# A change to a kernel

A Trainium2 kernel in raw Bass. Each change is traced through the code before it is run; then its result is given, and at the end why.

## The inputs

From the reference program:

~~~python
kernel_name = 'mk_adj_ffn_d2_adj_r2_eb9c73'
~~~

The reference program's inputs, by name, type and shape:

~~~text
x: float32 [4096, 128]
adj: float32 [4096, 4096]
L0_gnn_W: float32 [128, 128]
L0_gnn_b: float32 [128]
L0_ffn_W_in: float32 [128, 644]
L0_ffn_conv_w: float32 [384, 4]
L0_ffn_conv_b: float32 [384]
L0_ffn_dt_bias: float32 [4]
L0_ffn_A_log: float32 [4]
L0_ffn_D: float32 [4]
L0_ffn_norm_w: float32 [256]
L0_ffn_W_out: float32 [256, 128]
L0_ffn_W_lin: float32 [128, 128]
L0_ffn_b_lin: float32 [128]
L1_gnn_x2: float32 [4096, 128]
L1_gnn_eps1: float32 [1]
L1_gnn_eps2: float32 [1]
L1_gnn_W1: float32 [3, 128, 128]
L1_gnn_b1: float32 [3, 128]
L1_gnn_W2: float32 [3, 128, 128]
L1_gnn_b2: float32 [3, 128]
L1_gnn_Wm: float32 [128, 256]
L1_gnn_bm: float32 [128]
L1_ffn_Wr: float32 [128, 8]
L1_ffn_br: float32 [8]
L1_ffn_W1: float32 [8, 128, 128]
L1_ffn_b1: float32 [8, 128]
L1_ffn_g1: float32 [8, 128]
L1_ffn_be1: float32 [8, 128]
L1_ffn_m1: float32 [8, 128]
L1_ffn_v1: float32 [8, 128]
L1_ffn_W2: float32 [8, 128, 128]
L1_ffn_b2: float32 [8, 128]
L1_ffn_g2: float32 [8, 128]
L1_ffn_be2: float32 [8, 128]
L1_ffn_m2: float32 [8, 128]
L1_ffn_v2: float32 [8, 128]
L1_ffn_Wo: float32 [8, 128, 128]
L1_ffn_bo: float32 [8, 128]
~~~

## The kernel

This version passes the check below. Parts that the changes do not touch are left out, as marked.

~~~python
from contextlib import ExitStack
import concourse.bass as bass
from concourse import mybir
ALU = mybir.AluOpType
ACT = mybir.ActivationFunctionType
AX_X = mybir.AxisListType.X
F32 = mybir.dt.float32
F16 = mybir.dt.float16
BF16 = mybir.dt.bfloat16
T = 4096
D = 128
P = 128
NT = T // P
BT = 512
NB = T // BT
C = BT // P
GJ = 2
G = NT // GJ
SLOTS = 8
NBUF = 4
DI, DS, NH, HD = 256, 64, 4, 64
# ... lines 22 to 33 stand in the diff
    ("ident", P), ("barred", P), ("last", P), ("ones", P),
    ("g0_b", D), ("bm", D), ("b_lin", D), ("br", E),
    ("conv_w", 3 * TAPS), ("conv_b", 3), ("skip", 2), ("norm_w", 2), ("eps1", 1), ("eps2", 1),
    ("mlp1_b", 3), ("mlp2_b", 3),
# ... lines 38 to 49 left out
def ts(i, n):
    return bass.ts(i, n)
def wait(eng, sem, value):
    if isinstance(value, int) and value <= 0:
        return
    eng.wait_ge(sem, value)
def build(nc, x_in, x2_in, adj_in, par_in, out):
    with ExitStack() as ctx:
        def sb(name, shape):
            return ctx.enter_context(nc.sbuf_tensor(name, shape, F32))
        def sbt(name, shape, dtype):
            return ctx.enter_context(nc.sbuf_tensor(name, shape, dtype))
        def bank(name):
            return ctx.enter_context(nc.psum_tensor(name, [P, BT], F32))
        def sem(name):
            return ctx.enter_context(nc.semaphore(name))
        par = sb("par", [P, PARAMS])
# ... lines 67 to 72 stand in the diff
        dis = sb("dis", [P, NT])
        stats = sb("stats", [P, C, 6])
# ... lines 75 to 78 left out
        neg_half = sb("neg_half", [P, 2 * E])
        xhat = sb("xhat", [P, C, D])
# ... lines 81 to 88 stand in the diff
        gain = sb("gain", [P, 2])
        hid = [wide[:, i] for i in range(3)]
# ... lines 91 to 102 left out
        dt_row = wide[0:NH, 6]
        da_row = sb("da_row", [NH, BT])
        mid = sbt("mid", [NH, BT], BF16)
        rows = sbt("rows", [P, BT], BF16)
        pick = sbt("pick", [P, NH, P], BF16)
# ... lines 108 to 121 stand in the diff
        ssq = sb("ssq", [P, C])
        msq = sb("msq", [P, C])
        rms = sb("rms", [P, C])
        state = sb("state", [DS, DI])
# ... lines 126 to 132 stand in the diff
            a, b = COL[name]
            return par[0:rows, a + lo:(a + hi if hi is not None else b)]
# ... lines 135 to 143 stand in the diff
        b2, b3, b4, b5, b6, b7 = (bank(f"b{i}_ps") for i in range(2, 8))
        ident = pc("ident")
        par_loaded = sem("par_loaded")
        experts_loaded = sem("experts_loaded")
# ... lines 148 to 163 stand in the diff
        prep_dve = sem("prep_dve")
# ... lines 165 to 171 stand in the diff
                  "x2 x1b st_ps stmul st fhi flo").split()
        p1 = {n: sem("p1_" + n) for n in names1}
        names2 = ("z_sb mlp_ps h mg_ps xm x3 xt_ps xt_sb xt_hi xt_lo gl_ps lg mx sub ex sum rcp gate gt_ps gt_sb gb_ps gb "
                  "w1_ps h1 w2_ps h2 wo_ps acc").split()
        p2 = {n: sem("p2_" + n) for n in names2}
# ... lines 177 to 185 left out
        def counted(ph, b, q, kinds):
            before = sum(NB * sum(k in kinds for k in KINDS[i]) for i in range(ph))
            return before + b * sum(k in kinds for k in KINDS[ph]) + sum(k in kinds for k in KINDS[ph][:q + 1])
        def strip_loaded(ph, b, q):
            return 16 * ((ph * NB + b) * (G // SLOTS) + q // SLOTS + 1)
        def wait_strip_freed(eng, ph, b, q):
            kind = KINDS[ph][q]
            if kind == "F":
# ... lines 194 to 225 stand in the diff
                        wait_strip_freed(sp, ph, b, q - SLOTS)
                    elif not isinstance(b, int) or b > 0:
                        wait_strip_freed(sp, ph, b - 1, q + G - SLOTS)
# ... lines 229 to 239 stand in the diff
                    load(ph, b)
        @block.tensor
        def _(pe):
            def mm(o, l, r, start=True, stop=True, **k):
                return nc.tensor.matmul(o, l, r, start=start, stop=stop, **k)
            def adjacency(ph, b, lo, hi, stationary, halved, free_sem):
                for q in range(lo, hi):
                    if q == 0:
                        wait(pe, free_sem, b)
                    split = KINDS[ph][q] != "F"
                    if split:
                        wait(pe, lo_done[KINDS[ph][q]], counted(ph, b, q, KINDS[ph][q]))
                    else:
                        wait(pe, adj_loaded[q % SLOTS], strip_loaded(ph, b, q))
                    for j in range(GJ):
                        i = q * GJ + j
                        first, last = i == 0, i == NT - 1
# ... lines 257 to 263 stand in the diff
                    ins.then_inc(split_used if split else adj_used, 1)
            def transposes(src, dst, n, done):
# ... lines 266 to 322 stand in the diff
            pe.wait_ge(prep_pool, 8)
            def chunk_scores(a, c):
# ... lines 325 to 332 left out
                nc.tensor.transpose(b4[:, DI:DI + DS], bs[:, cc], pc("ident", 0, DS, rows=DS)).then_inc(p1["xT_ps"], 1)
# ... lines 334 to 338 left out
                for h in range(NH):
                    mm(b5[:, h * P:(h + 1) * P], pick[:, h, :], rows[:, cc], start=False, stop=False, skip_group_check=True)
                    ins = mm(b5[:, h * P:(h + 1) * P], rows[:, cc], unpick[:, h, :], start=False, stop=(h == NH - 1),
# ... lines 342 to 345 left out
            def chunk_outputs(a, c):
# ... lines 347 to 360 left out
                for h in range(NH):
                    ins = mm(b6[:, h * HD:(h + 1) * HD], decay[i][:, h, :], xdt[i][:, h * HD:(h + 1) * HD],
# ... lines 363 to 378 left out
            def iter1(b, here, before):
# ... lines 380 to 398 left out
                if before:
# ... lines 400 to 409 left out
                    for c in range(C):
                        bk = (b6, b7)[c // 2]
                        ins = mm(bk[:, c % 2 * DI:(c % 2 + 1) * DI], xhat_t[:, c * P:(c + 1) * P], pc("w_in", 0, DI))
# ... lines 413 to 415 left out
                if before:
# ... lines 417 to 419 left out
                    for k, src in enumerate((acum, dt_row[:])):
                        for c in range(C):
                            ins = nc.tensor.transpose(b5[:, (k * C + c) * NH:(k * C + c + 1) * NH],
# ... lines 423 to 430 left out
                for step in range(C + 3):
                    if before:
# ... lines 433 to 437 left out
                            chunk_turn(a, step - 2)
                        if step < C:
# ... lines 440 to 446 stand in the diff
            iter1(NB, False, True)
            pe.wait_ge(p1["flo"], NB)
            pe.wait_ge(p1["x2"], C * NB)
# ... lines 450 to 465 left out
            def expert_out(a, e):
# ... lines 467 to 469 left out
                for c in range(C):
                    ins = mm(b7[:, c * D:(c + 1) * D], h2[e % 2][:, c * P:(c + 1) * P], pc("ewo", e * D, (e + 1) * D))
                ins.then_inc(p2["wo_ps"], 1)
            def iter2(b, here, before):
# ... lines 474 to 481 left out
                if before:
# ... lines 483 to 489 left out
                    for c in range(C):
                        ins = mm(b3[:, c * D:(c + 1) * D], hid[2][:, c * P:(c + 1) * P], pc("wm", 0, D))
# ... lines 492 to 498 left out
                    for c in range(C):
                        ins = mm(b3[:, c * E:(c + 1) * E], xhat_t[:, c * P:(c + 1) * P], pc("wr"))
                    ins.then_inc(p2["gl_ps"], 1)
                    fill(1)
                    for e in range(E + 2):
# ... lines 504 to 507 left out
                        if e == 2:
                            wait(pe, p2["gate"], b)
                            for c in range(C):
                                ins = nc.tensor.transpose(b3[0:E, c * P:(c + 1) * P], gate[:, c, :], ident)
                            ins.then_inc(p2["gt_ps"], 1)
                        if e == 3:
                            wait(pe, p2["gt_sb"], b)
                            for c in range(C):
                                ins = mm(b3[:, c * D:(c + 1) * D], gate_t[:, c * P:(c + 1) * P], pc("bo", rows=E))
# ... lines 517 to 526 left out
            with pe.Fori(2, NB) as b:
                iter2(b, True, True)
            iter2(NB, False, True)
        @block.scalar
        def _(act):
# ... lines 532 to 584 stand in the diff
                A(feat16[:, ts(a, C), 0, :], fresh[:], ACT.Copy).then_inc(p1["fhi"], 1)
            def iter1(b, here, upcoming):
# ... lines 587 to 589 left out
                wait(act, split_used, block_done(1, a))
                wait(act, p1["zt_ps"], a)
                if isinstance(b, int) and b == 1:
                    wait(act, p0["mlp_ps"], 3 * NB)
                A(z_t[:], acc_ps[:], ACT.Copy).then_inc(p1["z_sb"], 1)
# ... lines 595 to 636 left out
                for step in range(C + 2):
# ... lines 638 to 648 left out
                    if step >= 2:
# ... lines 650 to 653 left out
                        A(y_t[i][:], y2[i][:], ACT.Square, accum_out=ssq[:, c:c + 1]).then_inc(p1["ssq"], 1)
                        wait(act, p1["yT_ps"], n + 1)
                        wait(act, p1["ssq"], n + 1)
                        A(y_t[i][:], b7[:, 0:DI], ACT.Copy).then_inc(p1["yT"], 1)
                    hi(min(at[step] + 2, G), min(at[step + 1] + 2, G))
                    if step == C:
# ... lines 660 to 667 stand in the diff
                iter1(b, (1, b), (1, b + 1))
            iter1(NB - 1, (1, NB - 1), (2, 0))
            iter1(NB, (2, 0), (2, 1))
            next_halves(NB - 1)
            def iter2(b, here, upcoming):
# ... lines 673 to 676 left out
                wait(act, split_used, block_done(2, a))
                wait(act, p2["mlp_ps"], 3 * a)
# ... lines 679 to 715 left out
        def _(dve):
            V = nc.vector
            def norm_stats(n, tile):
                norm_sums(n, tile)
                norm_aggregate(n)
# ... lines 721 to 725 left out
            def norm_aggregate(n):
                wait(dve, ln_norm, 4 * n)
# ... lines 728 to 731 left out
            def norm_apply(n, tile, dst):
                wait(dve, ln_rstd, n + 1)
                for c in range(C):
# ... lines 735 to 755 stand in the diff
                    V.tensor_scalar(skip_d[:, k, :], ident, pc("skip", k, k + 1), None, ALU.mult).then_inc(prep_dve, 1)
                dve.wait_ge(prep_pe, 1)
                for k in range(2):
                    V.tensor_scalar(w_ol[:, k, :], b6[:, k * P:(k + 1) * P], pc("norm_w", k, k + 1), None, ALU.mult).then_inc(prep_dve, 1)
                V.memset(rows[:], 0.0).then_inc(rows_set, 1)
                V.tensor_copy(pick[:], pc("pick").unsqueeze(2).broadcast_to([P, NH, P])).then_inc(rows_set, 1)
                V.tensor_scalar(unpick[:], pc("pick").unsqueeze(2).broadcast_to([P, NH, P]), -1.0, None, ALU.mult).then_inc(rows_set, 1)
                V.tensor_copy(ident16[:], ident).then_inc(rows_set, 1)
                V.tensor_copy(barred[:], pc("barred")).then_inc(rows_set, 1)
            def rows4(ap):
# ... lines 766 to 819 stand in the diff
                wait(dve, ln_norm, 4 * (NB + 2 * a + 2))
                wait(dve, p1["fhi"], a + 1)
                V.tensor_tensor(feat16[:, ts(a, C), 1, :], fresh[:], feat16[:, ts(a, C), 0, :], ALU.subtract).then_inc(p1["flo"], 1)
            def iter1(b, here, upcoming):
# ... lines 824 to 828 left out
                if late:
                    wait(dve, p1["x2"], C * a)
# ... lines 831 to 870 left out
                            V.tensor_tensor_scan(acum[:, cc], pc("ones", rows=NH), da_row[:, cc], 0.0, ALU.mult, ALU.add).then_inc(p1["scan"], 1)
# ... lines 872 to 899 left out
                for step in range(C + 3):
# ... lines 901 to 915 left out
                    if step < C:
# ... lines 917 to 919 left out
                        V.tensor_tensor(decay[i][:], decay[i][:], b2[:, 0:P].unsqueeze(1).broadcast_to([P, NH, P]), ALU.mult).then_inc(p1["m"], 1)
                    if step == C + 2:
                        make_lo(dve, "V", *upcoming, 0, 2)
                    if step >= 3:
# ... lines 924 to 927 left out
                        V.scalar_tensor_tensor(out=x[:, t0 + c, :], in0=tr_ps[:, 0:D], scalar=rms[:, c:c + 1], in1=x[:, t0 + c, :],
                                               op0=ALU.mult, op1=ALU.add).then_inc(p1["x2"], 1)
                    if step == 1:
# ... lines 931 to 938 stand in the diff
            iter1(NB - 1, (1, NB - 1), (2, 0))
            iter1(NB, (2, 0), (2, 1))
            n = 3 * NB - 1
            dve.wait_ge(p1["x2"], C * NB)
# ... lines 943 to 1007 left out
        def _(pool):
            Q = nc.gpsimd
            def norm_rstd(n):
                wait(pool, ln_aggr, 4 * n + 4)
                wait(pool, ln_rstd, n)
                hold(Q)
                Q.tensor_scalar(var[:], mv[:, :, 1], LN_EPS, None, ALU.add).then_inc(ln_var, 1)
                wait(pool, ln_var, n + 1)
                Q.tensor_tensor(rstd[:], var[:], neg_half[:, 0:C], ALU.pow).then_inc(ln_rstd, 1)
# ... lines 1017 to 1035 left out
            def degrees(a):
                wait(pool, p0["deg"], a + 1)
                d = p0["dis"]
                hold(Q)
                Q.tensor_scalar(dg[:, 0, :], deg[:], 0.0, None, ALU.is_equal).then_inc(d, 1)
                wait(pool, d, 5 * a + 1)
                Q.tensor_tensor(dg[:, 1, :], deg[:], dg[:, 0, :], ALU.add).then_inc(d, 1)
                Q.tensor_scalar(dg[:, 3, :], dg[:, 0, :], -1.0, 1.0, ALU.mult, ALU.add).then_inc(d, 1)
                wait(pool, d, 5 * a + 3)
                Q.tensor_tensor(dg[:, 2, :], dg[:, 1, :], neg_half[:, 0:C], ALU.pow).then_inc(d, 1)
                wait(pool, d, 5 * a + 4)
                Q.tensor_tensor(dis[:, ts(a, C)], dg[:, 2, :], dg[:, 3, :], ALU.mult).then_inc(d, 1)
            def own_share(a):
                tb = ts(a, C)
                wait(pool, p0["s32"], 4 * a + 4)
                wait(pool, p0["sx"], 2 * a)
                hold(Q)
                Q.tensor_tensor(decay[1][:], fresh[:], dis[:, tb].unsqueeze(2).broadcast_to([P, C, D]), ALU.mult).then_inc(p0["sx"], 1)
# ... lines 1054 to 1079 stand in the diff
                    norm_rstd(NB + 2 * a - 1)
                norm_rstd(NB + 2 * a)
                make_lo(pool, "Q", *here, LEAD, 8)
                tb = ts(a, C)
                wait(pool, ln_norm, 4 * (NB + 2 * a + 1))
                hold(Q)
                Q.tensor_tensor(x[:, tb, :], x[:, tb, :], pc("b_lin").unsqueeze(1).broadcast_to([P, C, D]), ALU.add).then_inc(p1["x1b"], 1)
                make_lo(pool, "Q", *here, 8, 12)
                for step in range(C + 2):
# ... lines 1089 to 1108 left out
                    if step >= 2:
# ... lines 1110 to 1113 left out
                        Q.tensor_scalar(msq[:, c:c + 1], ssq[:, c:c + 1], 1.0 / DI, RMS_EPS, ALU.mult, ALU.add).then_inc(p1["rv"], 1)
                        wait(pool, p1["rv"], n + 1)
                        wait(pool, p1["x2"], C * a)
# ... lines 1117 to 1124 stand in the diff
            iter1(NB - 1, (1, NB - 1), (2, 0))
            iter1(NB, (2, 0), None)
            norm_rstd(3 * NB - 1)
            make_lo(pool, "Q", 2, 0, 12, G)
# ... lines 1129 to 1152 left out
def kernel(**inputs):
# ... lines 1154 to 1167 left out
    for part in range(3):
# ... lines 1169 to 1191 left out
    put("mlp2_w", v["L1_gnn_W2"].transpose(2, 0, 1).reshape(D, 3 * D))
    put("wm", v["L1_gnn_Wm"].reshape(D, 2, D).transpose(2, 1, 0).reshape(D, 2 * D))
    put("wr", v["L1_ffn_Wr"])
    put("ew1", v["L1_ffn_W1"].transpose(1, 0, 2).reshape(D, E * D))
# ... lines 1196 to 1202 stand in the diff
    args = [nc.dram_tensor(n, a.shape, mybir.dt.from_np(a.dtype), kind="ExternalInput").ap() for n, a in arrays.items()]
    res = nc.dram_tensor("out_dram", (NB, P, C, D), F32, kind="ExternalOutput").ap()
# ... lines 1205 to 1207 left out
~~~

## The check

Each version is built for the chip and then run in the instruction-level simulator with its race detector on. The run must end, and the outputs must be finite and agree with the reference within bounds. A version can fail by a data race, a semaphore race, a deadlock, NaN or inf, wrong values, a read of memory that it has not written, or a refusal by the build. The simulator fills memory that was never written with NaN and refuses most reads of bytes that still belong to an earlier tile.

## Change 1, to the kernel above

~~~diff
--- before.py
+++ after.py
@@ -22,12 +22,12 @@
 TAPS = 4
 E = 8
 LN_EPS, RMS_EPS, BN_EPS = 1e-5, 1e-5, 1e-3
-KINDS = ["FQ" * 8, "FVFQFQFQFQFVFVFV", "VVQVVVQVQVQVVVQV"]
+KINDS = ["V" * 16, "FVFQFQFQFQFVFVFV", "VVQVVVQVQVQVVVQV"]
 CHUNK_FILL = (1, 0, 1, 1, 1, 1, 0)
 EXPERT_FILL = (0, 1, 1, 0, 1, 0, 1, 1, 1, 0)
-SUMS = G // 2
 EARLY = G - 2
 LEAD = 4
+NBUF0, LEAD0 = 8, 6
 SPLITS = [sum(k != "F" for k in kinds) for kinds in KINDS]
 assert all(n % NBUF == 0 for n in SPLITS) and all(k[-1] != "F" for k in KINDS)
 _WIDTHS = [
@@ -67,6 +67,7 @@
         ring = sb("ring", [P, SLOTS, GJ, BT])
         x = sb("x", [P, NT, D])
         halves = sbt("halves", [P, NBUF, 2, GJ, BT], F16)
+        union = sb("union", [P, 4, GJ * BT])
         sup = sb("sup", [P, NT, D])
         feat = sb("feat", [P, NT, D])
         side = sb("side", [P, NT, D])
@@ -81,8 +82,12 @@
         xhat_t = sb("xhat_t", [P, BT])
         z_t = sb("z_t", [P, BT])
         xt16 = sbt("xt16", [P, 2, BT], F16)
-        work = sb("work", [P, 7, BT])
-        part, pair, colsum = [work[:, 2 * k:2 * k + 2] for k in range(2)], work[:, 4:6], work[:, 6]
+        work = union[:, 0:3].rearrange("p a (b t) -> p (a b) t", b=2)
+        spans = union[:, 3]
+        halves0 = union[:].bitcast(F16).rearrange("p n (k j t) -> p n k j t", k=2, j=GJ)
+        colsum = sb("colsum", [P, BT])
+        ones16 = sbt("ones16", [P, 32], F16)
+        share = sb("share", [P, 1])
         wide = sb("wide", [P, 7, BT])
         deg = sb("deg", [P, C])
         dg = sb("dg", [P, 4, C])
@@ -108,14 +113,14 @@
         unpick = sbt("unpick", [P, NH, P], BF16)
         ident16 = sbt("ident16", [P, P], BF16)
         barred = sbt("barred", [P, P], BF16)
-        acum = work[0:NH, 6]
+        acum = colsum[0:NH, :]
         cols = sb("cols", [P, 2, C, NH])
         dec = sb("dec", [P, 3, C * NH])
         dece = sb("dece", [P, 3, C * NH])
         decay = [sb(f"decay{i}", [P, NH, P]) for i in range(2)]
         xt = [sb(f"xt{i}", [P, DI + DS]) for i in range(2)]
-        xdt = [sb(f"xdt{i}", [P, DI]) for i in range(2)]
-        xdd = [sb(f"xdd{i}", [P, DI]) for i in range(2)]
+        xdt = [spans[:, i * DI:(i + 1) * DI] for i in range(2)]
+        xdd = [spans[:, (2 + i) * DI:(3 + i) * DI] for i in range(2)]
         y = [sb(f"y{i}", [P, DI]) for i in range(2)]
         y2 = [sb(f"y2{i}", [P, DI]) for i in range(2)]
         y_t = [sb(f"y_t{i}", [P, DI]) for i in range(2)]
@@ -126,7 +131,7 @@
         lg = sb("lg", [P, 3, C, E])
         red = sb("red", [P, 3, C])
         gate = sb("gate", [P, C, E])
-        gate_t = work[0:E, 6]
+        gate_t = colsum[0:E, :]
         h1 = [wide[:, 3 + i] for i in range(2)]
         h2 = [wide[:, 5 + i] for i in range(2)]
         def pc(name, lo=0, hi=None, rows=P):
@@ -135,9 +140,9 @@
         def as_halves(t):
             return t[:].bitcast(F16).rearrange("p t (k d) -> p t k d", k=2)
         sup16, feat16 = as_halves(sup), as_halves(feat)
+        x2_stage = side
         ew1_stage = side[:, NT - E:, :]
         ew1_16 = pc("ew1").bitcast(F16).rearrange("p (e k d) -> p e k d", e=E, k=2)
-        x2_stage = wide[:, 0:4].rearrange("p a (b j d) -> p (a b) j d", b=2, j=GJ)
         fresh = decay[0]
         acc_ps = bank("acc_ps")
         tr_ps = bank("tr_ps")
@@ -148,16 +153,15 @@
         ew1_split = sem("ew1_split")
         x_loaded = sem("x_loaded")
         x_rest_loaded = sem("x_rest_loaded")
-        x2_loaded = sem("x2_loaded")
-        x2_odd_loaded = sem("x2_odd_loaded")
-        x2_split = sem("x2_split")
+        x2_loaded = [sem(f"x2_loaded{k}") for k in range(4)]
+        x2_hi = sem("x2_hi")
+        x2_lo = sem("x2_lo")
         rows_set = sem("rows_set")
         adj_loaded = [sem(f"adj_loaded{q}") for q in range(SLOTS)]
         adj_used = sem("adj_used")
         split_used = sem("split_used")
         hi_done = sem("hi_done")
         lo_done = {"V": sem("lo_done_v"), "Q": sem("lo_done_q")}
-        adj_summed = sem("adj_summed")
         out_stored = sem("out_stored")
         consts_set = sem("consts_set")
         prep_pe = sem("prep_pe")
@@ -165,7 +169,7 @@
         prep_act = sem("prep_act")
         prep_pool = sem("prep_pool")
         ln_stats, ln_aggr, ln_var, ln_rstd, ln_norm = (sem(n) for n in ("ln_stats", "ln_aggr", "ln_var", "ln_rstd", "ln_norm"))
-        names0 = "xt_ps deg_ps sup_ps mlp_ps mg_ps z_sb xt_sb h part colsum sup deg mg dis s32 shi slo sx sf".split()
+        names0 = "acc xt_ps deg_ps sup_ps mlp_ps mg_ps z_sb xt_sb h colsum sup deg mg dis s32 shi slo sx sf".split()
         p0 = {n: sem("p0_" + n) for n in names0}
         names1 = ("z_sb zt_ps x1 xt_ps xt_sb proj_ps zp_ps xbc dtact dtexp dtln dtrow scan zs conv carry act cols_ps cols "
                   "end_ps dec dece xT_ps xT rb_ps ee gt_ps m rest mid rows xdt xdd y_ps y0 y y2 ssq rv rms yT_ps yT o_ps "
@@ -194,32 +198,33 @@
                 wait(eng, adj_used, counted(ph, b, q, "F"))
             else:
                 wait(eng, lo_done[kind], counted(ph, b, q, kind))
-            if ph == 0:
-                wait(eng, adj_summed, G // 2 * b + q // 2 + 1)
         def block_done(ph, b):
             return counted(ph, b, G - 1, "VQ")
         def buffer(ph, q):
-            return (counted(ph, 0, q, "VQ") - 1) % NBUF
+            n = counted(ph, 0, q, "VQ") - 1
+            if ph == 0:
+                n = n % NBUF0
+                return halves[:, n] if n < NBUF else halves0[:, n - NBUF]
+            return halves[:, n % NBUF]
         def make_hi(act, ph, b, lo, hi):
             for q in range(lo, hi):
                 if KINDS[ph][q] == "F":
                     continue
                 wait(act, adj_loaded[q % SLOTS], strip_loaded(ph, b, q))
-                wait(act, split_used, counted(ph, b, q, "VQ") - NBUF)
-                nc.scalar.activation(halves[:, buffer(ph, q), 0], ring[:, q % SLOTS], ACT.Copy).then_inc(hi_done, 1)
+                wait(act, split_used, counted(ph, b, q, "VQ") - (NBUF0 if ph == 0 else NBUF))
+                nc.scalar.activation(buffer(ph, q)[:, 0], ring[:, q % SLOTS], ACT.Copy).then_inc(hi_done, 1)
         def make_lo(eng, kind, ph, b, lo, hi):
             for q in range(lo, hi):
                 if KINDS[ph][q] != kind:
                     continue
                 wait(eng, adj_loaded[q % SLOTS], strip_loaded(ph, b, q))
                 wait(eng, hi_done, counted(ph, b, q, "VQ"))
-                eng.tensor_tensor(halves[:, buffer(ph, q), 1], ring[:, q % SLOTS], halves[:, buffer(ph, q), 0],
+                eng.tensor_tensor(buffer(ph, q)[:, 1], ring[:, q % SLOTS], buffer(ph, q)[:, 0],
                                   ALU.subtract).then_inc(lo_done[kind], 1)
         block = ctx.enter_context(nc.Block())
         @block.sync
         def _(sp):
-            featv = feat[:].rearrange("p (s e j) d -> p s e j d", e=2, j=GJ)
-            stagev = x2_stage
+            chunk = NT // 4
             def load(ph, b):
                 for q in range(G):
                     if q >= SLOTS:
@@ -229,11 +234,10 @@
                     elif ph > 0:
                         wait_strip_freed(sp, ph - 1, NB - 1, q + G - SLOTS)
                     sp.dma_start(ring[:, q % SLOTS], adj_in[b, q]).then_inc(adj_loaded[q % SLOTS], 16)
-                    if ph == 0 and isinstance(b, int) and q == 0:
-                        for j in range(GJ):
-                            sp.dma_start(featv[:, :, 0, j], x2_in[0, j]).then_inc(x2_loaded, 16)
-            for j in range(GJ):
-                sp.dma_start(stagev[:, :, j], x2_in[1, j]).then_inc(x2_odd_loaded, 16)
+                    if ph == 0 and isinstance(b, int) and b == 0 and q in (1, 3, 5):
+                        k = (q + 1) // 2
+                        sp.dma_start(x2_stage[:, ts(k, chunk), :], x2_in[:, ts(k, chunk), :]).then_inc(x2_loaded[k], 16)
+            sp.dma_start(x2_stage[:, 0:chunk, :], x2_in[:, 0:chunk, :]).then_inc(x2_loaded[0], 16)
             for ph in range(3):
                 load(ph, 0)
                 with sp.Fori(1, NB) as b:
@@ -257,7 +261,7 @@
                         if not split:
                             ins = mm(acc_ps[:], stationary[:, i, :], ring[:, q % SLOTS, j, :], start=first, stop=last)
                             continue
-                        hi_lo = halves[:, buffer(ph, q)]
+                        hi_lo = buffer(ph, q)
                         mm(acc_ps[:], halved[:, i, 0, :], hi_lo[:, 0, j, :], start=first, stop=False)
                         mm(acc_ps[:], halved[:, i, 0, :], hi_lo[:, 1, j, :], start=False, stop=False)
                         ins = mm(acc_ps[:], halved[:, i, 1, :], hi_lo[:, 0, j, :], start=False, stop=last)
@@ -266,57 +270,104 @@
                 for c in range(n):
                     ins = nc.tensor.transpose(dst[:, c * P:(c + 1) * P], src(c), ident)
                 ins.then_inc(done, 1)
-            def iter0(b, here, before):
-                if before:
-                    wait(pe, p0["colsum"], SUMS * b)
-                    wait(pe, p0["deg"], b - 1)
-                    for c in range(C):
-                        ins = mm(b5[:, c:c + 1], colsum[:, c * P:(c + 1) * P], pc("ones", 0, 1))
-                    ins.then_inc(p0["deg_ps"], 1)
-                if here:
-                    adjacency(0, b, 0, 1, feat, feat16, p0["z_sb"])
-                    if isinstance(b, int) and b == 0:
-                        pe.wait_ge(x2_split, 4)
-                    adjacency(0, b, 1, 4, feat, feat16, None)
-                    if isinstance(b, int) and b == 0:
-                        pe.wait_ge(par_loaded, 16)
-                    wait(pe, ln_norm, 4 * (b + 1))
-                    transposes(lambda c: xhat[:, c, :], tr_ps, C, p0["xt_ps"])
-                for l in range(3):
-                    if before:
-                        if l == 0:
-                            wait(pe, p0["z_sb"], b)
-                            wait(pe, p0["h"], 3 * (b - 1))
+            def strips0(b, q0):
+                for q in (q0, q0 + 1):
+                    if q == 0:
+                        wait(pe, p0["z_sb"], b)
+                    wait(pe, lo_done["V"], counted(0, b, q, "V"))
+                    hi_lo = buffer(0, q)
+                    for j in range(GJ):
+                        i = q * GJ + j
+                        mm(acc_ps[:], feat16[:, i, 0, :], hi_lo[:, 0, j, :], start=i == 0, stop=False)
+                        mm(acc_ps[:], feat16[:, i, 0, :], hi_lo[:, 1, j, :], start=False, stop=False)
+                        ins = mm(acc_ps[:], feat16[:, i, 1, :], hi_lo[:, 0, j, :], start=False, stop=i == NT - 1)
+                    if q == G - 1:
+                        ins.then_inc(p0["acc"], 1)
+                if q0 == 0:
+                    wait(pe, p0["colsum"], b)
+                for q in (q0, q0 + 1):
+                    hi_lo = buffer(0, q)
+                    for g in range(2 * GJ):
+                        ins = mm(b7[32 * g:32 * (g + 1), :], ones16[:], hi_lo[:, g % 2, g // 2, :],
+                                 start=q == 0, stop=q == G - 1, tile_position=(0, 32 * g))
+                ins.then_inc(split_used, 2)
+            def degrees(a):
+                wait(pe, p0["colsum"], a + 1)
+                wait(pe, p0["deg"], a)
+                for c in range(C):
+                    ins = mm(b5[:, c:c + 1], colsum[:, c * P:(c + 1) * P], share[:])
+                ins.then_inc(p0["deg_ps"], 1)
+            def turn(b):
+                wait(pe, ln_norm, 4 * (b + 1))
+                wait(pe, p0["xt_sb"], b)
+                transposes(lambda c: xhat[:, c, :], tr_ps, C, p0["xt_ps"])
+            def support(b):
+                wait(pe, p0["xt_sb"], b + 1)
+                wait(pe, p0["sup"], b)
+                for c in range(C):
+                    ins = mm(b3[:, c * D:(c + 1) * D], xhat_t[:, c * P:(c + 1) * P], pc("g0_w"))
+                ins.then_inc(p0["sup_ps"], 1)
+            def mlp(a, l):
+                if l == 0:
+                    wait(pe, p0["z_sb"], a + 1)
+                wait(pe, p0["h"], 3 * a + l)
+                mm(b2[:], pc("mlp2_w", l * D, (l + 1) * D), z_t[:] if l == 0 else hid[l - 1][:]).then_inc(p0["mlp_ps"], 1)
+            def merge(a):
+                wait(pe, p0["h"], 3 * a + 3)
+                wait(pe, p0["mg"], a)
+                for c in range(C):
+                    ins = mm(b4[:, c * D:(c + 1) * D], hid[2][:, c * P:(c + 1) * P], pc("wm", D, 2 * D))
+                ins.then_inc(p0["mg_ps"], 1)
+            def iter0(b, before, follows):
+                first = isinstance(b, int) and b == 0
+                for k in range(G // 2):
+                    if first and k % 2 == 0:
+                        pe.wait_ge(x2_lo, k // 2 + 1)
+                    strips0(b, 2 * k)
+                    if k == 0:
+                        if before:
+                            degrees(b - 1)
+                            mlp(b - 1, 0)
+                    if k == 1:
+                        if first:
+                            pe.wait_ge(par_loaded, 16)
+                            turn(0)
                         else:
-                            wait(pe, p0["h"], 3 * (b - 1) + l)
-                        mm(b2[:], pc("mlp2_w", l * D, (l + 1) * D), z_t[:] if l == 0 else hid[l - 1][:]).then_inc(p0["mlp_ps"], 1)
-                    if here:
-                        adjacency(0, b, 4 * l + 4, 4 * l + (8 if l < 2 else 6), feat, feat16, None)
-                    if here and l == 0:
-                        wait(pe, p0["xt_sb"], b + 1)
-                        wait(pe, p0["sup"], b)
-                        for c in range(C):
-                            ins = mm(b3[:, c * D:(c + 1) * D], xhat_t[:, c * P:(c + 1) * P], pc("g0_w"))
-                        ins.then_inc(p0["sup_ps"], 1)
-                if before:
-                    wait(pe, p0["h"], 3 * b)
-                    wait(pe, p0["mg"], b - 1)
-                    for c in range(C):
-                        ins = mm(b4[:, c * D:(c + 1) * D], hid[2][:, c * P:(c + 1) * P], pc("wm", D, 2 * D))
-                    ins.then_inc(p0["mg_ps"], 1)
-                if here:
-                    adjacency(0, b, 14, 16, feat, feat16, None)
-            pe.wait_ge(x2_loaded, 32)
-            iter0(0, True, False)
+                            support(b)
+                    if k == 2:
+                        if first:
+                            support(0)
+                        if before:
+                            mlp(b - 1, 1)
+                    if k == 4 and before:
+                        mlp(b - 1, 2)
+                    if k == 6 and before:
+                        merge(b - 1)
+                if follows:
+                    turn(b + 1)
+            pe.wait_ge(consts_set, 4)
+            iter0(0, False, True)
             for k in range(2):
                 ins = mm(b6[:, k * P:(k + 1) * P], pc("w_out_t", k * P, (k + 1) * P), pc("w_lin"))
             ins.then_inc(prep_pe, 1)
-            iter0(1, True, True)
-            with pe.Fori(2, NB) as b:
+            with pe.Fori(1, NB - 1) as b:
                 iter0(b, True, True)
-            iter0(NB, False, True)
+            iter0(NB - 1, True, False)
+            pe.wait_ge(p0["z_sb"], NB)
+            pe.wait_ge(p0["sf"], NB - 1)
+            pe.wait_ge(p0["slo"], NB - 1)
+            adjacency(1, 0, 0, 2, sup, sup16, None)
+            degrees(NB - 1)
+            mlp(NB - 1, 0)
+            adjacency(1, 0, 2, 6, sup, sup16, None)
+            mlp(NB - 1, 1)
+            adjacency(1, 0, 6, 10, sup, sup16, None)
+            mlp(NB - 1, 2)
+            adjacency(1, 0, 10, 14, sup, sup16, None)
+            merge(NB - 1)
             pe.wait_ge(p0["sf"], NB)
             pe.wait_ge(p0["slo"], NB)
+            adjacency(1, 0, 14, G, sup, sup16, None)
             pe.wait_ge(p0["mg"], NB)
             pe.wait_ge(rows_set, 5)
             pe.wait_ge(prep_dve, 7)
@@ -440,7 +491,6 @@
                             chunk_scores(a, step)
                     fill(at, at + CHUNK_FILL[step])
                     at += CHUNK_FILL[step]
-            iter1(0, True, False)
             iter1(1, True, True)
             with pe.Fori(2, NB) as b:
                 iter1(b, True, True)
@@ -532,53 +582,75 @@
             A = nc.scalar.activation
             ew = COL["ew1"][0]
             act.dma_start(x[:, 0:C, :], x_in[:, 0:C, :]).then_inc(x_loaded, 16)
-            act.wait_ge(x2_loaded, 32)
+            def split_x2(k):
+                act.wait_ge(x2_loaded[k], 16)
+                A(feat16[:, ts(k, NT // 4), 0, :], x2_stage[:, ts(k, NT // 4), :], ACT.Copy).then_inc(x2_hi, 1)
+            split_x2(0)
             act.dma_start(par[:, 0:ew], par_in[:, 0:ew]).then_inc(par_loaded, 16)
             act.dma_start(x[:, C:, :], x_in[:, C:, :]).then_inc(x_rest_loaded, 16)
-            make_hi(act, 0, 0, 0, LEAD)
+            make_hi(act, 0, 0, 0, 2)
+            split_x2(1)
+            make_hi(act, 0, 0, 2, 4)
+            split_x2(2)
+            make_hi(act, 0, 0, 4, 6)
+            split_x2(3)
             act.wait_ge(par_loaded, 16)
             A(a_neg[:, 0:1], pc("a_log", rows=NH), ACT.Exp).then_inc(prep_act, 1)
-            def iter0(b, here, before, upcoming):
-                if before:
-                    if isinstance(b, int) and b == 1:
-                        act.wait_ge(prep_dve, 2)
-                    wait(act, split_used, block_done(0, b - 1))
-                    wait(act, p0["mlp_ps"], 3 * (b - 1))
-                    A(z_t[:], acc_ps[:], ACT.Identity, scale=gain[:, 1:2]).then_inc(p0["z_sb"], 1)
-                if here:
-                    make_hi(act, 0, b, LEAD, 6)
-                    wait(act, p0["xt_ps"], b + 1)
-                    wait(act, p0["sup_ps"], b)
-                    A(xhat_t[:], tr_ps[:], ACT.Copy).then_inc(p0["xt_sb"], 1)
-                    make_hi(act, 0, b, 6, 8)
-                for l in range(3):
-                    if before:
-                        wait(act, p0["mlp_ps"], 3 * (b - 1) + l + 1)
-                        if l == 2:
-                            wait(act, p0["mg_ps"], b - 1)
-                        A(hid[l][:], b2[:], ACT.Relu, bias=pc("mlp2_b", l, l + 1)).then_inc(p0["h"], 1)
-                    if here and l < 2:
-                        make_hi(act, 0, b, 4 * l + 4 + LEAD, 4 * l + 8 + LEAD)
-                if before:
-                    a = b - 1
-                    wait(act, p0["dis"], 5 * a + 5)
-                    wait(act, p0["sx"], 2 * a)
-                    wait(act, p0["slo"], a)
-                    for c in range(C):
-                        A(fresh[:, c, :], sup[:, 4 * a + c, :], ACT.Copy, scale=dis[:, ts(4 * a + c, 1)]).then_inc(p0["s32"], 1)
-                    wait(act, p0["s32"], 4 * a + 4)
-                    A(sup[:, ts(2 * a, GJ), :], fresh[:, 0:GJ, :], ACT.Copy).then_inc(p0["sf"], 1)
-                    A(sup16[:, ts(2 * a + 1, GJ), 0, :], fresh[:, GJ:, :], ACT.Copy).then_inc(p0["shi"], 1)
-                if upcoming:
-                    make_hi(act, *upcoming, 0, LEAD)
-            iter0(0, True, False, (0, 1))
+            def mean(a):
+                wait(act, p0["acc"], a + 1)
+                wait(act, p0["mlp_ps"], 3 * a)
+                A(z_t[:], acc_ps[:], ACT.Identity, scale=gain[:, 1:2]).then_inc(p0["z_sb"], 1)
+            def turned(b):
+                wait(act, p0["xt_ps"], b + 1)
+                wait(act, p0["sup_ps"], b)
+                A(xhat_t[:], tr_ps[:], ACT.Copy).then_inc(p0["xt_sb"], 1)
+            def layer(a, l):
+                wait(act, p0["mlp_ps"], 3 * a + l + 1)
+                if l == 2:
+                    wait(act, p0["mg_ps"], a)
+                A(hid[l][:], b2[:], ACT.Relu, bias=pc("mlp2_b", l, l + 1)).then_inc(p0["h"], 1)
+            def support(a):
+                wait(act, p0["dis"], 5 * a + 5)
+                wait(act, p0["sx"], 2 * a)
+                wait(act, p0["slo"], a)
+                for c in range(C):
+                    A(fresh[:, c, :], sup[:, 4 * a + c, :], ACT.Copy, scale=dis[:, ts(4 * a + c, 1)]).then_inc(p0["s32"], 1)
+                wait(act, p0["s32"], 4 * a + 4)
+                A(sup[:, ts(2 * a, GJ), :], fresh[:, 0:GJ, :], ACT.Copy).then_inc(p0["sf"], 1)
+                A(sup16[:, ts(2 * a + 1, GJ), 0, :], fresh[:, GJ:, :], ACT.Copy).then_inc(p0["shi"], 1)
+            make_hi(act, 0, 0, LEAD0, 8)
+            turned(0)
+            make_hi(act, 0, 0, 8, G)
+            make_hi(act, 0, 1, 0, LEAD0)
+            act.wait_ge(x2_lo, 4)
             act.dma_start(ew1_stage, par_in[:, ew:ew + E * D].rearrange("p (e d) -> p e d", e=E)).then_inc(experts_loaded, 16)
             act.dma_start(par[:, ew + E * D:], par_in[:, ew + E * D:]).then_inc(experts_loaded, 16)
-            iter0(1, True, True, (0, 2))
-            with act.Fori(2, NB - 1) as b:
-                iter0(b, True, True, (0, b + 1))
-            iter0(NB - 1, True, True, (1, 0))
-            iter0(NB, False, True, None)
+            def iter0(b):
+                mean(b - 1)
+                turned(b)
+                make_hi(act, 0, b, LEAD0, 8)
+                layer(b - 1, 0)
+                make_hi(act, 0, b, 8, 12)
+                layer(b - 1, 1)
+                make_hi(act, 0, b, 12, 14)
+                support(b - 1)
+                make_hi(act, 0, b, 14, G)
+                layer(b - 1, 2)
+            act.wait_ge(prep_dve, 2)
+            with act.Fori(1, NB - 1) as b:
+                iter0(b)
+                make_hi(act, 0, b + 1, 0, LEAD0)
+            iter0(NB - 1)
+            make_hi(act, 1, 0, 0, LEAD)
+            mean(NB - 1)
+            layer(NB - 1, 0)
+            make_hi(act, 1, 0, LEAD, 8)
+            support(NB - 1)
+            layer(NB - 1, 1)
+            make_hi(act, 1, 0, 8, 12)
+            layer(NB - 1, 2)
+            make_hi(act, 1, 0, 12, G)
+            make_hi(act, 1, 1, 0, LEAD)
             at = [sum(CHUNK_FILL[:k]) + 11 for k in range(C + 3)]
             def next_halves(a):
                 wait(act, ln_norm, 4 * (NB + 2 * a + 2))
@@ -660,8 +732,6 @@
                         make_hi(act, *upcoming, 0, 2)
                 if here != (2, 0):
                     make_hi(act, *upcoming, 2, LEAD)
-            make_hi(act, 1, 0, LEAD, G)
-            make_hi(act, 1, 1, 0, LEAD)
             act.wait_ge(p1["carry"], 3)
             iter1(1, (1, 1), (1, 2))
             with act.Fori(2, NB - 1) as b:
@@ -735,21 +805,24 @@
                     V.tensor_scalar(dst(c), tile(c), mv[:, c, 0:1], rstd[:, c:c + 1], ALU.subtract, ALU.mult).then_inc(ln_norm, 1)
             V.memset(neg_half[:], -0.5).then_inc(consts_set, 1)
             V.memset(state[:], 0.0).then_inc(consts_set, 1)
-            dve.wait_ge(consts_set, 2)
-            dve.wait_ge(x2_odd_loaded, 32)
-            odd = feat16.rearrange("p (s e j) k d -> p s e j k d", e=2, j=GJ)[:, :, 1]
-            for j in range(GJ):
-                V.tensor_copy(odd[:, :, j, 0], x2_stage[:, :, j]).then_inc(x2_split, 1)
-            dve.wait_ge(x2_split, 2)
-            for j in range(GJ):
-                V.tensor_tensor(odd[:, :, j, 1], x2_stage[:, :, j], odd[:, :, j, 0], ALU.subtract).then_inc(x2_split, 1)
+            V.memset(ones16[:], 1.0).then_inc(consts_set, 1)
+            V.memset(share[:], 1.0 / 32).then_inc(consts_set, 1)
+            dve.wait_ge(consts_set, 4)
+            def split_x2(k):
+                dve.wait_ge(x2_hi, k + 1)
+                t = ts(k, NT // 4)
+                V.tensor_tensor(feat16[:, t, 1, :], x2_stage[:, t, :], feat16[:, t, 0, :], ALU.subtract).then_inc(x2_lo, 1)
+            split_x2(0)
+            make_lo(dve, "V", 0, 0, 0, 2)
+            split_x2(1)
             dve.wait_ge(x_loaded, 16)
             norm_stats(0, lambda c: x[:, c, :])
             norm_apply(0, lambda c: x[:, c, :], lambda c: xhat[:, c, :])
-            def prepare():
+            def prepare_gain():
                 dve.wait_ge(par_loaded, 16)
                 V.tensor_scalar(gain[:, 0:1], pc("eps1"), 1.0, 1.0, ALU.add, ALU.add).then_inc(prep_dve, 1)
                 V.tensor_scalar(gain[:, 1:2], pc("eps2"), 1.0, 1.0, ALU.add, ALU.add).then_inc(prep_dve, 1)
+            def prepare():
                 dve.wait_ge(prep_act, 1)
                 V.tensor_scalar(a_neg[:, 1:2], a_neg[:, 0:1], -1.0, None, ALU.mult).then_inc(prep_dve, 1)
                 for k in range(2):
@@ -766,54 +839,82 @@
                 return ap[:].rearrange("p (c d) -> p c d", c=C)
             def bias4(name):
                 return pc(name).unsqueeze(1).broadcast_to([P, C, D])
-            def iter0(b, here, before, follows):
-                if before:
-                    wait(dve, p0["deg_ps"], b)
-                    wait(dve, p0["dis"], 5 * (b - 1))
-                    V.tensor_scalar(deg[:], b5[:, 0:C], 1.0, None, ALU.add).then_inc(p0["deg"], 1)
-                if here:
-                    for k in range(G // 2):
-                        for q in (2 * k, 2 * k + 1):
-                            wait(dve, adj_loaded[q % SLOTS], strip_loaded(0, b, q))
-                        dst = part[k % 2] if k else pair
-                        wait(dve, p0["colsum"], SUMS * b + max(k - 2, 0))
-                        s0 = 2 * k % SLOTS
-                        V.tensor_tensor(dst, ring[:, s0], ring[:, s0 + 1], ALU.add).then_inc(adj_summed, 1)
-                        if k:
-                            wait(dve, adj_summed, G // 2 * b + k + 1)
-                            wait(dve, p0["colsum"], SUMS * b + k - 1)
-                            V.tensor_tensor(pair, pair, part[k % 2], ALU.add).then_inc(p0["colsum"], 1)
-                        if k == 1 and follows:
-                            if isinstance(b, int) and b == 0:
-                                dve.wait_ge(x_rest_loaded, 16)
-                            norm_stats(b + 1, lambda c: x[:, 4 * (b + 1) + c, :])
-                        if k == 4:
-                            wait(dve, p0["sup_ps"], b + 1)
-                            V.tensor_tensor(sup[:, ts(b, C), :], rows4(b3), bias4("g0_b"), ALU.add).then_inc(p0["sup"], 1)
-                        if k == 6 and follows:
-                            wait(dve, p0["xt_ps"], b + 1)
-                            norm_apply(b + 1, lambda c: x[:, 4 * (b + 1) + c, :], lambda c: xhat[:, c, :])
-                    wait(dve, p0["colsum"], SUMS * b + SUMS - 1)
-                    wait(dve, p0["deg_ps"], b)
-                    V.tensor_tensor(colsum, pair[:, 0], pair[:, 1], ALU.add).then_inc(p0["colsum"], 1)
-                if before:
-                    a = b - 1
-                    wait(dve, p0["mg_ps"], b)
-                    V.tensor_tensor(side[:, ts(a, C), :], rows4(b4), bias4("bm"), ALU.add).then_inc(p0["mg"], 1)
-                    wait(dve, p0["shi"], b)
-                    odd = ts(2 * a + 1, GJ)
-                    V.tensor_tensor(sup16[:, odd, 1, :], fresh[:, GJ:, :], sup16[:, odd, 0, :], ALU.subtract).then_inc(p0["slo"], 1)
-            iter0(0, True, False, True)
+            def row_sums(a):
+                wait(dve, split_used, block_done(0, a))
+                wait(dve, p0["deg_ps"], a)
+                V.tensor_copy(colsum[:], b7[:]).then_inc(p0["colsum"], 1)
+            def degree(a):
+                wait(dve, p0["deg_ps"], a + 1)
+                wait(dve, p0["dis"], 5 * a)
+                V.tensor_scalar(deg[:], b5[:, 0:C], 1.0, None, ALU.add).then_inc(p0["deg"], 1)
+            def support(b):
+                wait(dve, p0["sup_ps"], b + 1)
+                V.tensor_tensor(sup[:, ts(b, C), :], rows4(b3), bias4("g0_b"), ALU.add).then_inc(p0["sup"], 1)
+            def merged(a):
+                wait(dve, p0["mg_ps"], a + 1)
+                V.tensor_tensor(side[:, ts(a, C), :], rows4(b4), bias4("bm"), ALU.add).then_inc(p0["mg"], 1)
+            def support_lo(a):
+                wait(dve, p0["shi"], a + 1)
+                odd = ts(2 * a + 1, GJ)
+                V.tensor_tensor(sup16[:, odd, 1, :], fresh[:, GJ:, :], sup16[:, odd, 0, :], ALU.subtract).then_inc(p0["slo"], 1)
+            def next_stats(b):
+                norm_stats(b, lambda c: x[:, 4 * b + c, :])
+            def next_apply(b):
+                wait(dve, p0["xt_ps"], b)
+                norm_apply(b, lambda c: x[:, 4 * b + c, :], lambda c: xhat[:, c, :])
+            make_lo(dve, "V", 0, 0, 2, 4)
+            split_x2(2)
+            make_lo(dve, "V", 0, 0, 4, 6)
+            split_x2(3)
+            make_lo(dve, "V", 0, 0, 6, 8)
+            prepare_gain()
+            dve.wait_ge(x_rest_loaded, 16)
+            next_stats(1)
+            make_lo(dve, "V", 0, 0, 8, 10)
+            support(0)
+            make_lo(dve, "V", 0, 0, 10, 14)
+            next_apply(1)
+            make_lo(dve, "V", 0, 0, 14, G)
+            make_lo(dve, "V", 0, 1, 0, LEAD0)
+            def iter0(b, follows):
+                row_sums(b - 1)
+                make_lo(dve, "V", 0, b, LEAD0, 8)
+                degree(b - 1)
+                make_lo(dve, "V", 0, b, 8, 10)
+                if follows:
+                    next_stats(b + 1)
+                support(b)
+                make_lo(dve, "V", 0, b, 10, 13)
+                if follows:
+                    next_apply(b + 1)
+                make_lo(dve, "V", 0, b, 13, 15)
+                support_lo(b - 1)
+                make_lo(dve, "V", 0, b, 15, G)
+            iter0(1, True)
+            make_lo(dve, "V", 0, 2, 0, LEAD0 - 2)
+            merged(0)
+            make_lo(dve, "V", 0, 2, LEAD0 - 2, LEAD0)
             prepare()
-            iter0(1, True, True, True)
             dve.wait_ge(experts_loaded, 32)
             V.tensor_copy(ew1_16[:, :, 0], ew1_stage).then_inc(ew1_split, 1)
             dve.wait_ge(ew1_split, 1)
             V.tensor_tensor(ew1_16[:, :, 1], ew1_stage, ew1_16[:, :, 0], ALU.subtract).then_inc(ew1_split, 1)
             with dve.Fori(2, NB - 1) as b:
-                iter0(b, True, True, True)
-            iter0(NB - 1, True, True, False)
-            iter0(NB, False, True, False)
+                iter0(b, True)
+                make_lo(dve, "V", 0, b + 1, 0, LEAD0 - 2)
+                merged(b - 1)
+                make_lo(dve, "V", 0, b + 1, LEAD0 - 2, LEAD0)
+            iter0(NB - 1, False)
+            make_lo(dve, "V", 1, 0, 0, LEAD)
+            merged(NB - 2)
+            row_sums(NB - 1)
+            degree(NB - 1)
+            make_lo(dve, "V", 1, 0, LEAD, 10)
+            support_lo(NB - 1)
+            make_lo(dve, "V", 1, 0, 10, 14)
+            merged(NB - 1)
+            make_lo(dve, "V", 1, 0, 14, G)
+            make_lo(dve, "V", 1, 1, 0, 2)
             for k in range(3):
                 V.memset(xbc[k][:, 0:TAPS - 1], 0.0).then_inc(p1["carry"], 1)
             def next_halves(a):
@@ -931,8 +1032,6 @@
                         lo(12, 14)
                     if step == 3:
                         lo(14, G)
-            make_lo(dve, "V", 1, 0, 0, G)
-            make_lo(dve, "V", 1, 1, 0, 2)
             iter1(1, (1, 1), (1, 2))
             with dve.Fori(2, NB - 1) as b:
                 iter1(b, (1, b), (1, b + 1))
@@ -1054,26 +1153,22 @@
                 wait(pool, p0["sx"], 2 * a + 1)
                 hold(Q)
                 Q.tensor_tensor(x[:, tb, :], x[:, tb, :], decay[1][:], ALU.add).then_inc(p0["sx"], 1)
-            def iter0(b, before, upcoming, norm):
-                if before:
-                    degrees(b - 1)
-                make_lo(pool, "Q", 0, b, LEAD, 8)
-                if norm:
-                    norm_rstd(b + 1)
-                make_lo(pool, "Q", 0, b, 8, G)
-                if before:
-                    own_share(b - 1)
-                if upcoming:
-                    make_lo(pool, "Q", *upcoming, 0, LEAD)
-            make_lo(pool, "Q", 0, 0, 0, LEAD)
-            iter0(0, False, (0, 1), True)
+            norm_rstd(1)
             batch_norm()
-            iter0(1, True, (0, 2), True)
-            with pool.Fori(2, NB - 1) as b:
-                iter0(b, True, (0, b + 1), True)
-            iter0(NB - 1, True, None, False)
+            def iter0(b):
+                degrees(b - 1)
+                norm_rstd(b + 1)
+                own_share(b - 1)
+            with pool.Fori(1, NB - 1) as b:
+                iter0(b)
+            degrees(NB - 2)
+            own_share(NB - 2)
+            make_lo(pool, "Q", 1, 0, 0, LEAD)
             degrees(NB - 1)
+            make_lo(pool, "Q", 1, 0, LEAD, 6)
             own_share(NB - 1)
+            make_lo(pool, "Q", 1, 0, 6, G)
+            make_lo(pool, "Q", 1, 1, 0, LEAD)
             def iter1(b, here, upcoming):
                 a = b - 1
                 if not isinstance(b, int) or b > 1:
@@ -1117,8 +1212,6 @@
                         Q.tensor_tensor(rms[:, c:c + 1], msq[:, c:c + 1], neg_half[:, 0:1], ALU.pow).then_inc(p1["rms"], 1)
                 if upcoming:
                     make_lo(pool, "Q", *upcoming, 0, LEAD)
-            make_lo(pool, "Q", 1, 0, 0, G)
-            make_lo(pool, "Q", 1, 1, 0, LEAD)
             iter1(1, (1, 1), (1, 2))
             with pool.Fori(2, NB - 1) as b:
                 iter1(b, (1, b), (1, b + 1))
@@ -1196,7 +1289,7 @@
     put("ew2", v["L1_ffn_W2"].transpose(1, 0, 2).reshape(D, E * D))
     put("ewo", v["L1_ffn_Wo"].transpose(1, 0, 2).reshape(D, E * D))
     x = np.ascontiguousarray(v["x"].reshape(NT, P, D).transpose(1, 0, 2))
-    x2 = np.ascontiguousarray(v["L1_gnn_x2"].reshape(G // 2, 2, GJ, P, D).transpose(1, 2, 3, 0, 4))
+    x2 = np.ascontiguousarray(v["L1_gnn_x2"].reshape(NT, P, D).transpose(1, 0, 2))
     arrays = {"x_dram": x, "x2_dram": x2,
               "adj_dram": adj, "par_dram": par}
     nc = bacc.Bacc("TRN2", target_bir_lowering=False, num_devices=1)
~~~

### Trace

1. The hunks, in order.
 - `KINDS[0]` becomes sixteen V strips; `SUMS` goes; `NBUF0, LEAD0 = 8, 6` arrive.
 - `union` [P,4,1024] F32 hosts `work` (6 rows), `spans` (`xdt`, `xdd`) and four fp16 buffers `halves0`.
 - `colsum`, `ones16` and `share` are new tensors; `acum` and `gate_t` move onto `colsum`.
 - `x2_stage` is now `side`; semaphores `x2_loaded[0..3]`, `x2_hi`, `x2_lo` and `p0["acc"]` are new; `adj_summed` and `part` go.
 - `buffer`, `make_hi` and `make_lo` know eight buffers in phase 0.
 - SP loads x2 in quarters.
 - PE: `strips0`, row sums in `b7` through `tile_position`, rebuilt `iter0`; phase 1 block 0 is moved into the tail.
 - ACT, DVE and Pool are reordered; `x2_dram` changes layout.

2. Layouts. `union[:].bitcast(F16)` is [P,4,2048], and 2·2·512 = 2048, so `halves0[:, n]` is [P,2,2,512], like `halves[:, n]`. `work` is 3·2 = 6 rows of 512, and `spans` is four pieces of 256. Row 6 of the old `work` served the three names now on `colsum`. Other uses of `work` are left out. Space: removed 14336 + 4096 = 18432 bytes; added 16384 + 2048 + 64 + 4 = 18500. Growth is 68 bytes before padding.

3. Buffer reuse in phase 0. Strip q takes buffer q mod 8, and 16 strips per block keep this independent of b. Strip 8 of block 0 waits `split_used` ≥ 9−8 = 1. PE raises it by 2 on the last row-sum matmul of a pair, so the value 2 covers both users. Block 1 strip 5 waits 22−8 = 14, given by pair 12,13. The skill page on PSUM has matmuls complete in program order, so that last increment covers the earlier reads too.

4. Phase 0 to phase 1. Is a phase-0 buffer overwritten early? Phase 1 q=1 is split 129: buffer 128 mod 4 = 0, wait ≥ 125. `halves[:,0]` was last used by q=8 of block 7, split 121. Splits 130, 131 and 132 wait 126, 127 and 128 and reuse splits 122, 123 and 124. All are safe. `halves0` is last read by PE in pair 14,15; DVE's `row_sums(NB - 1)` waits 128, and ACT reaches phase 1 only behind `mlp_ps`, issued later on PE. That is sufficient for `work` and `spans`.

5. x2. PE waits `x2_lo` ≥ k//2+1 at pairs 0, 2, 4, 6; a quarter is 8 tiles, two pairs. Each `x2_lo` is behind `x2_hi`, itself behind its own DMA semaphore at 16. The expert DMA overwrites `side[:, 24:32]`, but `act.wait_ge(x2_lo, 4)` precedes it. `merged(0)` follows all DVE splits, and they have waited for ACT's reads. `merged(6)` follows the DVE expert split. The host layout [P,NT,D] matches the slices.

6. Row sums. Four matmuls per strip write `b7[32*g:32*(g+1)]`, g = 0..3, for (hi,lo)×(j). Does one `start` clear another group's bits? Each group owns one quadrant, and the clear covers only the written quadrants. All have row tile 0 and starts 0/32/64/96, a legal column tile. Column tiles may share a bank on disjoint partitions. Each group holds 32 equal rows, so a 1/32 column restores hi+lo for both j; DVE adds 1.0 as before. DVE copies `b7` after `split_used` 16(a+1); PE restarts after `wait(pe, p0["colsum"], b)`. `colsum` is rewritten after `deg_ps` ≥ a. No overlap is left.

7. Other banks. `acc_ps`: mean waits `acc` ≥ a+1, and the next start waits `z_sb` ≥ b. In the tail PE waits `z_sb` ≥ 8, and adjacency's own wait with value 0 returns early. `tr_ps`: `turn` waits `xt_sb` ≥ b. `b3`, `b4`, `b5` and `b2` are guarded by `sup`, `mg`, `deg` and `h`.

8. Start-up by hand. PE: strips 0,1; strips 2,3; `turn(0)`. DVE gives lo 0,1, split 1, norm 0, lo 2,3: enough. ACT finishes splits and strips up to 7, then `turned(0)`, then strips 8..15 at waits 1..8. `next_apply(1)` needs `xt_ps` 1, given. `turn(1)` ends block 0 and needs `ln_norm` 8, given by DVE. Pool's visible `norm_rstd(1)`, then 2..7, equals the old sequence; the first one is in left-out lines, as is `batch_norm`.

9. Middle trip, b=1. DVE copies `colsum`; PE does strips 0,1, degrees(0), mlp. ACT layer 0 needs `mlp_ps` 1, present. Strip 11 waits 20, pair k=1. Layer 1 needs `mlp_ps` 2 after strips 4,5. ACT support(0) needs `dis` 5: Pool degrees(0) after DVE degree(0). Strips 14,15 wait 24. Layer 2 needs `mlp_ps` 3 after strips 8,9. `merge` needs layer 2, which precedes the next block's hi strips. DVE `next_apply(2)` needs `ln_rstd` 3 from Pool, which is past degrees(0). No cycle.

10. Tail. PE has `sf` 7 and `slo` 7, covering tiles 0..27, strips 0..13; strips 14,15 come after both reach 8. Strip 5 lo is Pool's, after degrees(7), which needs PE's `degrees(NB - 1)`, issued before adjacency 2..6. Strips 7, 9 follow own_share(7), which needs ACT support(7), issued before layer 1. DVE handles 11, 13 before merged(7). SP's strip 14 needs PE's strip 6, issued after mlp 1; ACT asks for strip 15 after layer 2, later still. It drains.

11. Could removing `iter1(0, True, False)` lose something? Its replacement issues all 16 strips with the same counts; ACT and DVE had only strip work for that block. Ring release in phase 0 loses `adj_summed`, but its summing reads are gone and `lo_done` waits `hi_done`.

12. Does the +2 increment break a wait? One engine raises `split_used`, in order, and every count above holds. The overview's rule that compute semaphores go by 1 is the one visible doubt; it does not say that the build rejects 2. Semaphores grow by 2 net.

13. Numbers: dropping lo·lo, as the odd strips already did, leaves about 22 bits. fp16 sums of hi and lo accumulate in fp32.

14. Forecast: no fault was found. The riskiest new access is the union shared by fp16 buffers and phase-1 data, closed by `wait(dve, split_used, block_done(0, a))` and PE order; remaining doubts are the increment of 2, the quadrant groups under the group check, and hidden lines.

Verdict before the run: it passes the check (chance of passing: 77 in 100).

### Result

The version passed the check.

## Why change 1 passed

A near version deadlocked:

~~~text
DeadlockException: Deadlock detected!
simulate(): machine quiescent with 18 timeline(s) still parked — deadlock:
  Core 0: DVE waits for PE, PE waits for DVE.
  The program has branches, so an instruction said to be still to come may never run.
  Core 0: DVE is stuck at I-5017 (TensorTensor, kernel.py:855): p0_mg_ps (Sem141) is 7 and must be >= 8. PE I-1337 (Matmult, kernel.py:248) would add 1, but comes 10 instructions after I-1326, where PE is stuck.
[cut]
~~~

From that version to this one:

~~~diff
--- before.py
+++ after.py
@@ -912,7 +912,7 @@
             make_lo(dve, "V", 1, 0, LEAD, 10)
             support_lo(NB - 1)
-            make_lo(dve, "V", 1, 0, 10, 12)
+            make_lo(dve, "V", 1, 0, 10, 14)
             merged(NB - 1)
-            make_lo(dve, "V", 1, 0, 12, G)
+            make_lo(dve, "V", 1, 0, 14, G)
             make_lo(dve, "V", 1, 1, 0, 2)
             for k in range(3):
~~~

The place most easily broken is the tail, where phase 1 block 0 is interleaved with the merge of phase 0 block 7. `KINDS[1]` gives strips 11 and 13 to V, so DVE makes their lo halves. PE issues `adjacency(1, 0, 10, 14, sup, sup16, None)` and only then `merge(NB - 1)`. DVE must therefore finish strip 13 before `merged(NB - 1)`, whose wait is `p0["mg_ps"]` ≥ 8. The line that does this is `make_lo(dve, "V", 1, 0, 10, 14)`.

The near version stopped that call at 12. DVE then made strip 11 and parked at `merged(NB - 1)`, while strip 13's lo half lay behind it. The message shows this: `p0_mg_ps` is 7 and must be ≥ 8, DVE stands at I-5017, and PE's I-1337 would add the missing 1 but comes 10 instructions after I-1326, where PE is stuck. The message does not print PE's wait; it is likely strip 13's `lo_done["V"]`.

The other feeders close too. ACT makes strip 13's hi half after `layer(NB - 1, 2)`, whose `mlp(NB - 1, 2)` PE issues before strips 10 to 13. The rule, from the code and the message: each engine takes its stream in order, so work that PE needs before an increment must stand before DVE's wait for that increment.

On a chip. No chip run of this version is shown, and a pass in the simulator leaves that open.

The trace in hindsight. The forecast was right. Step 10 decided it: "DVE handles 11, 13 before merged(7)" is the ordering the near version lacked.

Step 4 is false in "ACT reaches phase 1 only behind `mlp_ps`, issued later on PE": `make_hi(act, 1, 0, 0, LEAD)` stands before `mean(NB - 1)`, and the last `mlp_ps` wait before it is 21, raised at k == 4 of block 7. Those writes go to `halves`, guarded by `split_used` ≥ 125 and on.

Step 9 is false in "Strips 14,15 wait 24": strip 14 waits 31 − 8 = 23, strip 15 waits 24.

The result settles, for build and simulator, the increment of 2 and the quadrant groups in `b7`. Step 8's `norm_rstd(0)` and step 11's content of `iter1(0, True, False)` rest on left-out lines; step 13's 22 bits is an estimate.

To carry over. When a later phase's strips are interleaved with an earlier block's tail, check for each engine's wait that everything the producing engine must consume before that increment is issued ahead of the wait, using the strip-kind table to see which engine makes each strip.
